# A change to a kernel

A Trainium2 kernel in raw Bass. Each change is traced through the code before it is run; then its result is given, and at the end why.

## The inputs

From the reference program:

~~~python
kernel_name = 'mk_hybrid_d1_jaxref_r8_d2a28d'
~~~

The reference program's inputs, by name, type and shape:

~~~text
L0_attn_a_x: float32 [32, 256, 128]
L0_attn_a_W_qkv: float32 [384, 128]
L0_attn_a_b_qkv: float32 [384]
L0_attn_a_W_out: float32 [128, 128]
L0_attn_a_b_out: float32 [128]
L0_attn_b_Wq: float32 [128, 128]
L0_attn_b_Wk: float32 [128, 128]
L0_attn_b_Wv: float32 [128, 128]
L0_attn_b_Wp: float32 [128, 128]
L0_attn_b_pos_emb_k: float32 [256, 8]
L0_ffn_gate_w: float32 [32, 128]
L0_ffn_gate_bias: float32 [32]
L0_ffn_w_gate: float32 [32, 64, 128]
L0_ffn_w_up: float32 [32, 64, 128]
L0_ffn_w_down: float32 [32, 128, 64]
L0_ffn_sh_gate: float32 [128, 128]
L0_ffn_sh_up: float32 [128, 128]
L0_ffn_sh_down: float32 [128, 128]
~~~

## The kernel

This version passes the check below. Parts that the changes do not touch are left out, as marked.

~~~python
import concourse.bass as bass
from concourse import mybir
from contextlib import ExitStack
BATCH, T, D = 32, 256, 128
P = 128
HALVES = T // P
H = 16
HD = D // H
TOPK = int(T * 0.3)
NE, NI = 32, 64
EB = NE * NI // P
NBLK = EB + 1
NG, GSZ = 8, NE // 8
REL = 128
PAD32 = 32
CH = H // 4
J = 8
A = T // J
HG = 8
VW = HD + 1
EPS = 1e-5
SCALE_A = float(D) ** -0.5
SCALE_B = float(HD) ** -0.5
ROUTED_SCALE = 2.5
GONE = -3.0e38
GONE_BELOW = -2.9e38
class Own:
    def __init__(self, eng, sem):
        self.eng, self.sem, self.n = eng, sem, 0
    def mark(self, ins):
        ins.then_inc(self.sem, 1)
        self.n += 1
        return self.n
    def need(self, n):
        self.eng.wait_ge(self.sem, n)
    def link(self, ins):
        self.need(self.mark(ins))
# ... lines 38 to 43 left out
def build(nc, x, W_qkv, b_qkv, W_out, b_out, Wq, Wk, Wv, Wp, pos, gate_w, gate_bias,
# ... lines 45 to 49 left out
    AX = mybir.AxisListType.X
    ctx = ExitStack()
    with ctx:
        def sb(name, shape, dt=f32):
            return ctx.enter_context(nc.sbuf_tensor(name, shape, dt))
        def sem(name):
            return ctx.enter_context(nc.semaphore(name))
        bank = [ctx.enter_context(nc.psum_tensor(f"bank{i}", [P, 512], f32)) for i in range(8)]
        misc = bank[6:8]
        xres = sb("xres", [P, BATCH * HALVES, D])
        ident = sb("ident", [P, P])
# ... lines 61 to 87 left out
        xn = sb("xn", [P, HALVES, D])
        xT = sb("xT", [P, T])
        mx = sb("mx", [P, HALVES, 8])
# ... lines 91 to 97 stand in the diff
        oT = sb("oT", [P, T])
        sctx = ctx.enter_context(ExitStack())
        def sb_setup(name, shape):
            return sctx.enter_context(nc.sbuf_tensor(name, shape, f32))
        stage = sb_setup("stage", [P, 3, EB, P])
# ... lines 103 to 127 left out
        with nc.Block() as block:
            @block.sync
            def _(sp):
# ... lines 131 to 188 left out
            def _(dve):
# ... lines 190 to 215 left out
                mid = T - J + (J - 1) - REL
# ... lines 217 to 219 left out
                tail = 2 * T + J - mid - 2 * REL
# ... lines 221 to 242 left out
        def sems(tag, names):
            return {n: sem(f"{tag}_{n}") for n in names.split()}
        sctx.close()
        GT = 16
        GROUPS = BATCH * 2
        NB4 = 4
# ... lines 249 to 254 stand in the diff
        q4 = ab("q4", [P, 2, CH, T])
        k4 = ab("k4", [P, 2, CH, T])
        vaug4 = ab("vaug4", [P, 2, HALVES, H, PAD32])
        SS = ab("SS", [P, NB4, GT, T])
        xTc = ab("xTc", [P, T])
        xsum = ab("xsum", [P, 2])
        ktok = ab("ktok", [P, HALVES, D])
        qtok = ab("qtok", [P, HALVES, D])
        qnat = ab("qnat", [P, T])
        gram = ab("gram", [P, D])
        prod = ab("prod", [P, HALVES * H, HD])
        sig = ab("sig", [P, 2, H, HALVES])
        var = ab("var", [P, HALVES * H])
# ... lines 268 to 274 stand in the diff
        shift = ab("shift", [P, GT])
        hi_t = ab("hi_t", [P, 2, GT])
        kk = ab("kk", [P, 2, GT])
# ... lines 278 to 290 stand in the diff
        ring = ab("ring", [P, 4, HALVES, T])
        bnat = ab("bnat", [P, 1])
        bq = ab("bq", [1, D])
        ones128 = ab("ones128", [P, 1])
# ... lines 295 to 301 stand in the diff
        o_all = O[:, 0:HALVES * H * VW].rearrange("p (n w) -> p n w", w=VW)
        def runs(t, lag=0, n=GROUPS):
            return not isinstance(t, int) or 0 <= t - lag < n
        def wait(eng, sm, v):
# ... lines 306 to 313 stand in the diff
            if not isinstance(b, int):
                return b * len(order) + first - sum(max(lag, 0) for lag in order.values()) + list(order).index(what)
            n = first
# ... lines 317 to 322 left out
        def signs(t, what, tiles=GT):
# ... lines 324 to 326 left out
            for c in range(t + 1):
                for o, lag in SIGNS.items():
                    if c == t and o == what:
                        return n + tiles
                    n += GT * (0 <= c - lag < GROUPS)
        def m0_before(b, what):
# ... lines 333 to 338 stand in the diff
            for u in range(4):
                step(u, 0, u)
            with eng.Fori(*BODY) as i:
                for u in range(4):
# ... lines 343 to 349 stand in the diff
            def _(pool):
                own = Own(pool, s["pown"])
                pool.memset(half_p[:, :], 0.5)
                pool.memset(ones128[:, :], 1.0)
                pool.memset(mask_bd[:, :, :], 1.0).then_inc(s["ini"], 1)
                pool.wait_ge(s["ini"], 1)
                pool.affine_select(out=mask_bd[:, :, :], in_=mask_bd[:, :, :], compare_op=ALU.is_ge, fill=0.0, base=0,
                                   pattern=[[-HD, H], [0, HD]], channel_multiplier=1).then_inc(s["ini"], 1)
                pool.iota(iota[:, :, :], [[0, GT], [1, 15]], base=1, channel_multiplier=0,
                          allow_small_or_imprecise_dtypes=True)
                pool.wait_ge(s["ini"], 2)
                pool.affine_select(out=mask_bd[:, :, :], in_=mask_bd[:, :, :], compare_op=ALU.is_ge, fill=0.0, base=HD - 1,
                                   pattern=[[HD, H], [0, HD]], channel_multiplier=-1).then_inc(s["ini"], 1)
                def front(b):
# ... lines 364 to 366 left out
                def guess(b, par):
# ... lines 368 to 372 left out
                    pool.sem_inc(s["u0"], 2)
# ... lines 374 to 376 left out
                def step(t, b, u):
                    par, even = u // 2 % 2, u % 2 == 0
                    bb = t // 2 if isinstance(t, int) else b
                    ahead = not isinstance(bb, int) or 0 <= bb < BATCH - 1
                    def move(k, done, prev, out):
                        wait(pool, s["signs"], signs(t, ("c1", "c2")[k]))
                        kp = kap[:, par, 8 * (u % 2):8 * (u % 2) + 8, :].rearrange("p h i -> p (h i)")
                        pool.sem_inc(s["pgate"], 1)
                        own.link(pool.tensor_scalar(shift[:, :], acc[:, k, u, :], float(T - 2 * TARGET), -0.5 * GAIN[k], ALU.add, ALU.mult))
# ... lines 386 to 404 stand in the diff
            @block.sync
            def _(sp):
                sp.dma_start(bnat[:, :], b_qkv[0:D].rearrange("(n a) -> n a", a=1), allow_slow_non_contiguous=True).then_inc(s["inid"], 16)
                sp.dma_start(bq[:, :], b_qkv[0:D].rearrange("(a n) -> a n", a=1)).then_inc(s["inid"], 16)
                sp.wait_ge(s["inid"], 32)
            @block.tensor
            def _(pe):
                pe.wait_ge(s["ini"], 3)
                pe.wait_ge(s["inid"], 32)
                def use0(n):
                    wait(pe, s["m0c"], n)
                def use1(n):
                    wait(pe, s["m1c"], n)
                def turn_x(b, n):
# ... lines 419 to 422 left out
                    last.then_inc(s["m0"], 1)
# ... lines 424 to 437 left out
                    nc.tensor.matmul(M0[:, 0:T], wqT_a[:, :], xT[:, :], start=True, stop=True).then_inc(s["m0"], 1)
                def k_rows(n):
# ... lines 440 to 443 left out
                def q_rows(n):
# ... lines 445 to 449 left out
                def moments(n):
# ... lines 451 to 454 left out
                def spreads(n):
# ... lines 456 to 463 left out
                wait(pe, s["m0c"], 6)
                for n, f in enumerate((k_rows, q_rows, moments, spreads)):
                    f(n)
                def scores(t, h, u):
                    g = 8 * (u % 2) + h
                    par = u // 2 % 2
                    wait(pe, s["evac"], GT * t + (-2, 0)[h] if h < 2 else GT * t + 2 * h - 4)
# ... lines 471 to 475 left out
                scores(0, 0, 0)
                scores(0, 1, 0)
                def step(t, b, u):
# ... lines 479 to 503 stand in the diff
                        wait(pe, s["oc"], t - 2)
                        use1(m1_before(bb, "n0" if even else "n1"))
                        for i in range(HALVES):
                            for c in range(2):
# ... lines 508 to 514 stand in the diff
                        last.then_inc(s["m0"], 1)
                    def project_o():
                        wait(pe, s["m0c"], m0_before(bb, "oT") + 1)
                        use1(m1_before(bb, "y"))
                        for i in range(HALVES):
                            nc.tensor.matmul(M1[:, i * P:(i + 1) * P], oT[:, i * P:(i + 1) * P], woT[:, :], start=True, stop=False)
                            last = nc.tensor.matmul(M1[:, i * P:(i + 1) * P], ones1[:, :], bo[:, :], start=False, stop=True)
                        last.then_inc(s["m1"], 1)
                    tail = runs(bb, 2, BATCH)
# ... lines 524 to 565 stand in the diff
                own = Own(act, s["aown"])
                act.wait_ge(s["inid"], 32)
                def take_x(n):
                    wait(act, s["m0"], n + 1)
                    own.link(nc.scalar.activation(xT[:, :], M0[:, 0:T], ACT.Copy, accum_out=xsum[:, 0:1]))
                    own.link(nc.scalar.mul(xsum[:, 1:2], xsum[:, 0:1], -1.0 / T))
                    nc.scalar.activation(xTc[:, :], xT[:, :], ACT.Identity, bias=xsum[:, 1:2]).then_inc(s["m0c"], 1)
                def take_q(m, par, n):
                    wait(act, s["m0"], n + 1)
                    for j in range(2):
                        c = 2 * (m % 2) + j
                        if m < 2:
                            last = nc.scalar.activation(q4[:, par, c, :], M0[:, j * T:(j + 1) * T], ACT.Identity, bias=bqk[:, 0, c:c + 1])
# ... lines 579 to 588 stand in the diff
                take_x(0)
                for m in range(4):
# ... lines 591 to 603 stand in the diff
                    front = not isinstance(bb, int) or 0 <= bb < BATCH - 1
                    def count(tt, k, uu, bias, ready, done, part=range(GT)):
                        if part[0] == 0:
                            wait(act, s[ready], tt + 1)
                        for c in part:
# ... lines 609 to 652 stand in the diff
            @block.vector
# ... lines 654 to 659 stand in the diff
                dve.wait_ge(s["ini"], 3)
                def statistics(b):
# ... lines 662 to 671 left out
                def normed(b):
                    dve.wait_ge(s["rstd"], b + 1)
                    for h in range(HALVES):
                        n = V.tensor_scalar(xn[:, h, :], xrow(b, h), mv[:, h, 0:1], rstd[:, h:h + 1], ALU.subtract, ALU.mult)
                    n.then_inc(s["xn"], 1)
                def take_k(n):
                    wait(dve, s["m1"], n + 1)
                    V.tensor_copy(ktok[:, :, :].rearrange("p i d -> p (i d)"), M1[:, 0:T]).then_inc(s["m1c"], 1)
                def take_qr(n):
                    wait(dve, s["m1"], n + 1)
                    V.tensor_copy(qtok[:, :, :].rearrange("p i d -> p (i d)"), M1[:, 0:T]).then_inc(s["m1c"], 1)
                def take_g(n):
                    wait(dve, s["m1"], n + 1)
                    V.tensor_tensor(gram[:, :], M1[:, 0:P], mask_bd[:, :, :].rearrange("p h d -> p (h d)"), ALU.mult).then_inc(s["m1c"], 1)
                def take_mom(b, n):
                    wait(dve, s["m1"], n + 1)
                    wait(dve, s["m1c"], n - 1)
                    V.tensor_tensor(prod[:, :, :].rearrange("p n d -> p (n d)"), M1[:, 0:T], qtok[:, :, :].rearrange("p i d -> p (i d)"),
                                    ALU.mult).then_inc(s["m1c"], 1)
# ... lines 691 to 699 left out
                def step(t, b, u):
                    par, even = u // 2 % 2, u % 2 == 0
                    bb = t // 2 if isinstance(t, int) else b
                    front = not isinstance(bb, int) or 0 <= bb < BATCH - 1
                    tail = runs(bb, 2, BATCH)
                    z1 = (u + 3) % 4
                    z2 = (u + 2) % 4
# ... lines 707 to 712 stand in the diff
                            V.tensor_scalar(SS[:, (u + 1) % 4, c, :], S[h % 3][:, i * T:(i + 1) * T], 1.0, -3.0e38, ALU.mult, ALU.max,
# ... lines 714 to 742 stand in the diff
                        sums = M1[:, :].rearrange("p (i h w) -> p i h w", i=HALVES, h=8)
                        own.link(V.reciprocal(rinv8[:, :, :], sums[:, :, :, HD]))
                        q = 8 * ((u + 1) % 2)
                        V.tensor_tensor(onrm[:, :, :].rearrange("p i (h d) -> p i h d", d=HD)[:, :, q:q + 8, :], sums[:, :, :, 0:HD],
                                        rinv8[:, :, :].unsqueeze(3).to_broadcast([P, HALVES, 8, HD]), ALU.mult).then_inc(s["m1c"], 1)
                        wait(dve, s["m1c"], n1 + 1)
                        dve.sem_inc(s["on"], 1)
                    def check_flags():
                        n1 = m1_before(bb, "f0" if even else "f1")
                        wait(dve, s["m1"], n1 + 1)
                        V.tensor_copy(flags[:, 0:GT], M1[0:1, 0:GT]).then_inc(s["m1c"], 1)
                        wait(dve, s["m1c"], n1 + 1)
# ... lines 755 to 816 stand in the diff
                def redo(dve, V, z):
                    slow = Own(dve, s["slow"])
                    any_failed = dve.value_load(flags[0:1, GT:GT + 1], min_val=0, max_val=P)
                    with dve.If(any_failed > 0):
                        for c in range(GT):
                            failed = dve.value_load(flags[0:1, c:c + 1], min_val=0, max_val=P)
                            with dve.If(failed > 0):
# ... lines 824 to 826 left out
                                for r in range(TOPK // 8 + 1):
                                    slow.link(V.max(mx[:, 0, :], src if r == 0 else w))
# ... lines 829 to 837 stand in the diff
        NBUF = 4
        def xrow(b, h):
# ... lines 840 to 842 left out
        def wait(eng, sm, v):
            if not (isinstance(v, int) and v <= 0):
                eng.wait_ge(sm, v)
        def experts(tag):
# ... lines 847 to 872 left out
            M = bank[3]
# ... lines 874 to 893 left out
            with nc.Block() as block:
                @block.gpsimd
                def _(pool):
# ... lines 897 to 1026 left out
                def _(dve):
# ... lines 1028 to 1031 left out
                        dve.sem_inc(s["gate"], 1)
# ... lines 1033 to 1038 left out
                    def normed(b):
                        dve.wait_ge(s["rstd"], b + 1)
                        for h in range(HALVES):
                            n = V.tensor_scalar(xn[:, h, :], xrow(b, h), mv[:, h, 0:1], rstd[:, h:h + 1], ALU.subtract, ALU.mult)
                        n.then_inc(s["xn"], 1)
# ... lines 1044 to 1131 left out
                    dve.wait_ge(s["yused"], BATCH)
# ... lines 1133 to 1135 left out
        def bb_(name, shape):
            return bctx.enter_context(nc.sbuf_tensor(name, shape, f32))
# ... lines 1138 to 1143 left out
        q1 = bb_("q1", [P, A, HG, J])
# ... lines 1145 to 1147 left out
        qTb = bb_("qTb", [P, 2, J, A])
        kTb = bb_("kTb", [P, 2, T])
        probb = bb_("probb", [P, 4, 2, T])
# ... lines 1151 to 1157 stand in the diff
        PT = bank[4:6]
        O, M = bank[6], bank[7]
        LOADS = 16 * KEYS
# ... lines 1161 to 1164 left out
        WEIGH = {0: (1, 0), 1: (1, 4), 4: (0, 0), 5: (0, 4)}
# ... lines 1166 to 1186 left out
        with nc.Block() as block:
            @block.gpsimd
            def _(pool):
# ... lines 1190 to 1213 left out
            def _(sp):
# ... lines 1215 to 1268 left out
                def weigh(b, par, g, k):
                    if k == 0:
                        pe.wait_ge(s["pt"], UNITS * b + 8 * g + 8)
                        wait(pe, s["oc"], 2 * b + g)
                    hh, t = k // 2, k % 2
                    for c in range(4):
                        h = 4 * hh + c
                        last = nc.tensor.matmul(O[PAD32 * c:PAD32 * (c + 1), hh * P:(hh + 1) * P],
                                                vpad[:, par, t, h, :], pTb[:, g, t, h, :],
                                                start=(t == 0), stop=(t == HALVES - 1), tile_position=(0, PAD32 * c))
                    if k == 2 * HH - 1:
                        last.then_inc(s["pv"], 1)
# ... lines 1281 to 1286 left out
                def turn_o(b, n):
                    pe.wait_ge(s["on"], 2 * b + 2)
                    wait(pe, s["mc"], n)
                    for i in range(HALVES):
                        last = nc.tensor.transpose(M[:, i * P:(i + 1) * P], onrm[:, i, :], ident[:, :])
                    last.then_inc(s["m"], 1)
                def project_o(n):
                    wait(pe, s["mc"], n)
                    for i in range(HALVES):
                        last = nc.tensor.matmul(M[:, i * P:(i + 1) * P], oT[:, i * P:(i + 1) * P], wpT[:, :], start=True, stop=True)
                    last.then_inc(s["m"], 1)
# ... lines 1298 to 1366 left out
                def exponentials(b, u):
                    act.wait_ge(s["nmax"], UNITS * b + u + 1)
                    wait(act, s["pused"], UNITS * b + u - 3)
                    for i in range(2):
                        last = nc.scalar.activation(probb[:, u % 4, i, :], S[u % 4][:, i * T:(i + 1) * T], ACT.Exp,
                                                    bias=nmx[:, u % 4, i:i + 1], scale=1.0)
                    last.then_inc(s["exp"], 1)
                def copy_pt(b, u):
                    p, hg = u // 2, u % 2
                    g, r = p // PER, p % PER
                    act.wait_ge(s["pused"], UNITS * b + u + 1)
                    if r == 0 and hg == 0:
                        wait(act, s["pv"], 2 * b + (g - 1))
                    nc.scalar.copy(pTb[:, g, :, HG * hg:HG * (hg + 1), 4 * J * r:4 * J * (r + 1)],
                                   PT[u % 2][:, :].rearrange("p (t h r) -> p t h r", t=2, h=HG)).then_inc(s["pt"], 1)
# ... lines 1382 to 1422 left out
                    dve.sem_inc(s["gate"], 1)
# ... lines 1424 to 1429 left out
                def normed(b):
                    dve.wait_ge(s["rstd"], b + 1)
                    for h in range(HALVES):
                        n = V.tensor_scalar(xn[:, h, :], xrow(b, h), mv[:, h, 0:1], rstd[:, h:h + 1], ALU.subtract, ALU.mult)
                    n.then_inc(s["xn"], 1)
# ... lines 1435 to 1447 left out
                    dve.sem_inc(s["on"], 1)
# ... lines 1449 to 1518 left out
~~~

## The check

Each version is built for the chip and then run in the instruction-level simulator with its race detector on. The run must end, and the outputs must be finite and agree with the reference within bounds. A version can fail by a data race, a semaphore race, a deadlock, NaN or inf, wrong values, a read of memory that it has not written, or a refusal by the build. The simulator fills memory that was never written with NaN and refuses most reads of bytes that still belong to an earlier tile. The race detector takes semaphore waits and drains, with what follows from them, as order. Queue order serves between TensorE's matmuls and transposes, except in the row-tile case below; on another engine it does not order a compute instruction's write after an earlier compute instruction's read, whatever the distance. It also counts as data races, when nothing orders them, two engines on one PSUM bank and 32-partition quadrant, reads included; two matmuls from different row tiles of one tiling mode into one bank and quadrant; and two Pool instructions in which different Q7 cores both read or both write the same 16 partitions, the cores being counted from each operand's start partition. A wait on an engine's compute instruction covers its earlier compute instructions. Most reads of SBUF or PSUM bytes last written under another tensor's name are refused, padding included.

## Change 1, to the kernel above

~~~diff
--- before.py
+++ after.py
@@ -91,7 +91,8 @@
         mlast = sb("mlast", [P, HALVES, 8])
         nb = sb("nb", [P, 2, HALVES])
         work = sb("work", [P, HALVES, T])
-        prob = sb("prob", [P, 2, HALVES, T])
+        gone = sb("gone", [P, 4, HALVES, T], bf16)
+        minus = sb("minus", [P, P], bf16)
         pT = sb("pT", [P, 2, HALVES, T])
         rinv = sb("rinv", [P, HALVES * H])
         onrm = sb("onrm", [P, HALVES, D])
@@ -249,6 +250,8 @@
         TARGET = TOPK - 8
         Z0, DENS = 0.626, 0.328
         GAIN = (0.7, 0.5)
+        DOWN = 2.0 ** -12
+        STEEP, FAR, APART = 1.0e15, 1.0e20, 1.0 - 2.0 ** -20
         actx = ctx.enter_context(ExitStack())
         def ab(name, shape, dt=f32):
             return actx.enter_context(nc.sbuf_tensor(name, shape, dt))
@@ -268,7 +271,7 @@
         kap = ab("kap", [P, 2, H, HALVES])
         nt0 = ab("nt0", [P, 2, H, HALVES])
         mxs = ab("mxs", [P, NB4, GT])
-        nbs = ab("nbs", [P, NB4, GT])
+        nmx = ab("nmx", [P, NB4, GT])
         acc = ab("acc", [P, 3, NB4, GT])
         nt = ab("nt", [P, 2, GT])
         tmp = ab("tmp", [P, GT])
@@ -278,13 +281,15 @@
         osum = ab("osum", [P, 2, T])
         rinv8 = ab("rinv8", [P, HALVES, 8])
         zt = ab("zt", [P, 2, T])
-        L = ab("L", [P, GT, 16])
+        vraw = ab("vraw", [P, HALVES * H, HD])
+        L = ab("L", [P, 2, GT, 16])
         iota = ab("iota", [P, GT, 15])
         oh = ab("oh", [P, GT, 15])
-        pick = ab("pick", [P, GT, 15])
+        pick = ab("pick", [P, 2, GT, 15])
         nxt = ab("nxt", [P, GT])
         mid = ab("mid", [P, NB4, GT])
         fine = ab("fine", [P, NB4, GT])
+        cut = ab("cut", [P, NB4, GT])
         fail = ab("fail", [P, GT])
         flags = ab("flags", [1, GT + 1], mybir.dt.int32)
         junk = ab("junk", [P, 2, T], mybir.dt.bfloat16)
@@ -295,7 +300,7 @@
         half_p = ab("half_p", [P, HALVES * H])
         mask_bd = ab("mask_bd", [P, H, HD])
         s = sems("a", "mv rstd xn m0 m0c m1 m1c var sig scores evac signs u0 u1 u2 thr failed flag okay "
-                      "exp p pused pt pv on own aown pown slow oc gate pgate upper ini inid")
+                      "diff out pused pt pv on own aown pown slow oc gate pgate upper vput ini inid")
         S = bank[0:3]
         PT = bank[3:5]
         O = bank[5]
@@ -306,8 +311,8 @@
             if not (isinstance(v, int) and v <= 0):
                 eng.wait_ge(sm, v)
         M0, M1 = misc
-        USES = ({"v": 0, "xT": -1, "oT": 2, "q0": -1, "q1": -1, "k0": -1, "k1": -1, "qn": -1},
-                {"f0": 1, "n0": 2, "y": 2, "f1": 1, "n1": 1, "ktok": -1, "qtok": -1, "gram": -1, "mom": -1})
+        USES = ({"v": 0, "xT": -1, "q0": -1, "q1": -1, "k0": -1, "k1": -1, "qn": -1, "oT": 2},
+                {"f0": 1, "n0": 2, "ktok": -1, "qtok": -1, "f1": 1, "gram": -1, "mom": -1, "n1": 1, "y": 2})
         def before(m, b, what):
             order = USES[m]
             first = sum(lag == -1 for lag in order.values())
@@ -333,6 +338,10 @@
             return before(0, b, what)
         def m1_before(b, what):
             return before(1, b, what)
+        HALF = 4
+        def stage(t, u, h):
+            late = 3 if h < HALF else 2
+            return t - late, (u - late) % 4, (h + HALF) % 8
         BODY = (1, BATCH // 2 - 1)
         def schedule(eng, step):
             step(-1, -1, 3)
@@ -343,7 +352,7 @@
                     step(i * 4 + u, i * 2 + u // 2, u)
             for i in (BODY[1], BODY[1] + 1):
                 for u in range(4):
-                    if 4 * i + u <= GROUPS + 2:
+                    if 4 * i + u <= GROUPS + 3:
                         step(4 * i + u, 2 * i + u // 2, u)
         with nc.Block() as block:
             @block.gpsimd
@@ -386,19 +395,42 @@
                         own.link(pool.tensor_tensor(shift[:, :], shift[:, :], kp, ALU.mult))
                         pool.tensor_tensor(out, prev, shift[:, :], ALU.add).then_inc(s[done], 1)
                         pool.wait_ge(s[done], t + 1)
+                    def differences(lag, heads):
+                        if not runs(t, lag):
+                            return
+                        for h in heads:
+                            wait(pool, s["pused"], 8 * (t - lag) + h - 3)
+                            pool.sem_inc(s["pgate"], 1)
+                            for i in range(HALVES):
+                                c = 2 * h + i
+                                last = pool.tensor_scalar(ring[:, h % 4, i, :], SS[:, (u - lag) % 4, c, :], nmx[:, (u - lag) % 4, c:c + 1], DOWN,
+                                                          ALU.add, ALU.mult)
+                            last.then_inc(s["diff"], 1)
                     if runs(t, 1):
                         wait(pool, s["signs"], signs(t - 1, "c3"))
+                        wait(pool, s["failed"], t - 2)
                         pool.sem_inc(s["pgate"], 1)
                         own.mark(pool.tensor_scalar(hi_t[:, u % 2, :], nt[:, 1, :], -1.0, None, ALU.mult))
                         own.link(pool.tensor_scalar(kk[:, u % 2, :], acc[:, 2, (u + 3) % 4, :], -0.5, float(TOPK - T // 2), ALU.mult, ALU.add))
                         pool.sem_inc(s["upper"], 1)
+                    differences(3, (6, 7))
                     if even and ahead:
                         front(bb + 1)
                     if runs(t):
                         move(0, "u1", nt0[:, par, 8 * (u % 2):8 * (u % 2) + 8, :].rearrange("p h i -> p (h i)"), nt[:, 0, :])
+                    if runs(t, 2):
+                        wait(pool, s["okay"], t - 1)
+                    differences(2, (0, 1, 2))
+                    if runs(t):
                         move(1, "u2", nt[:, 0, :], nt[:, 1, :])
                     if not even and ahead:
                         guess(bb + 1, (par + 1) % 2)
+                    differences(2, (3, 4, 5))
+                    if even and runs(bb, 0, BATCH):
+                        wait(pool, s["m0c"], m0_before(bb, "v") + 1)
+                        wait(pool, s["pv"], 8 * (t - 2))
+                        pool.sem_inc(s["pgate"], 1)
+                        pool.tensor_copy(vaug4[:, par, :, :, 0:HD].rearrange("p t h d -> p (t h) d"), vraw[:, :, :]).then_inc(s["vput"], 1)
                     if u == 3:
                         own.end()
                 schedule(pool, step)
@@ -479,25 +511,32 @@
                     even = u % 2 == 0
                     bb = t // 2 if isinstance(t, int) else b
                     front = not isinstance(bb, int) or 0 <= bb < BATCH - 1
-                    if runs(t, 2):
+                    def judged():
                         wait(pe, s["failed"], t - 1)
                         use1(m1_before(bb, "f0" if even else "f1"))
                         nc.tensor.matmul(M1[0:1, 0:GT], ones128[:, :], fail[:, :], start=True, stop=True).then_inc(s["m1"], 1)
-                    def turn(h):
-                        wait(pe, s["p"], 8 * (t - 2) + h + 1)
+                    def turn(g, h):
+                        if not runs(g):
+                            return
+                        wait(pe, s["diff"], 8 * g + h + 1)
+                        wait(pe, s["out"], 8 * g + h + 1)
+                        wait(pe, s["pt"], 8 * g + h - 1)
                         for i in range(HALVES):
                             for k in range(HALVES):
-                                last = nc.tensor.transpose(PT[h % 2][:, k * T + i * P:k * T + (i + 1) * P],
-                                                           prob[:, h % 2, i, k * P:(k + 1) * P], ident[:, :])
+                                o = PT[h % 2][:, k * T + i * P:k * T + (i + 1) * P]
+                                nc.tensor.matmul(o, ring[:, h % 4, i, k * P:(k + 1) * P], ident[:, :], start=True, stop=False)
+                                last = nc.tensor.matmul(o, gone[:, h % 4, i, k * P:(k + 1) * P], minus[:, :], start=False, stop=True)
                         last.then_inc(s["pused"], 1)
-                    def weigh(h):
-                        g = 8 * (u % 2) + h
-                        wait(pe, s["pt"], 8 * (t - 2) + h + 1)
+                    def weigh(g, v, h):
+                        if not runs(g):
+                            return
+                        wait(pe, s["pt"], 8 * g + h + 1)
                         if h == 0:
-                            wait(pe, s["oc"], t - 2)
+                            wait(pe, s["oc"], g)
+                            pe.wait_ge(s["vput"], bb)
                         for k in range(HALVES):
                             last = nc.tensor.matmul(O[PAD32 * (h % 4):PAD32 * (h % 4 + 1), (h // 4) * T:(h // 4 + 1) * T],
-                                                    vaug4[:, (u // 2 + 1) % 2, k, g, :], pT[:, h % 2, k, :],
+                                                    vaug4[:, v // 2, k, 8 * (v % 2) + h, :], pT[:, h % 2, k, :],
                                                     start=(k == 0), stop=(k == HALVES - 1), tile_position=(0, PAD32 * (h % 4)))
                         last.then_inc(s["pv"], 1)
                     def turn_sums():
@@ -508,7 +547,7 @@
                                 last = nc.tensor.transpose(M1[:, (i * 2 + c) * P:(i * 2 + c + 1) * P], osum[:, c, i * P:(i + 1) * P], ident[:, :])
                         last.then_inc(s["m1"], 1)
                     def turn_o():
-                        pe.wait_ge(s["on"], t - 2)
+                        pe.wait_ge(s["on"], 2 * (bb - 1))
                         use0(m0_before(bb, "oT"))
                         for i in range(HALVES):
                             last = nc.tensor.transpose(M0[:, i * P:(i + 1) * P], onrm[:, i, :], ident[:, :])
@@ -524,42 +563,45 @@
                     for h in range(8):
                         if h + 2 < 8 and runs(t, -1):
                             scores(t + 1, h + 2, u + 1)
-                        if runs(t, 2) and h >= 1:
-                            turn(h - 1)
+                        g, v, hh = stage(t, u, h)
+                        if hh >= 1:
+                            turn(g, hh - 1)
+                        else:
+                            turn(t - 3, 7)
+                            weigh(t - 3, (u + 1) % 4, 6)
                         if even:
                             if h == 0 and runs(bb, 0, BATCH):
                                 values(m0_before(bb, "v"))
                             if h == 2 and front:
                                 turn_x(bb + 1, m0_before(bb, "xT"))
-                            if h == 3 and tail:
-                                turn_o()
-                            if h == 5 and tail:
-                                project_o()
                             if front:
                                 for m in ({4: (0, 1), 5: (2,), 6: (3,)}.get(h, ())):
                                     project(m, m0_before(bb, ("q0", "q1", "k0", "k1")[m]))
                                 if h == 7:
                                     queries(m0_before(bb, "qn"))
-                        elif front and 2 <= h <= 5:
-                            if h == 2:
+                        else:
+                            if h == 0 and tail:
+                                turn_o()
+                            if h == 0 and front:
                                 wait(pe, s["m0c"], m0_before(bb, "qn") + 1)
-                            (k_rows, q_rows, moments, spreads)[h - 2](m1_before(bb, ("ktok", "qtok", "gram", "mom")[h - 2]))
-                        if h == 1 and runs(t, 3):
+                            if h in (0, 1, 3, 4) and front:
+                                m = (0, 1, 3, 4).index(h)
+                                (k_rows, q_rows, moments, spreads)[m](m1_before(bb, ("ktok", "qtok", "gram", "mom")[m]))
+                            if h == 6 and tail:
+                                project_o()
+                        if h == 2 and runs(t, 2):
+                            judged()
+                        if h == 5 and runs(t, 3):
                             turn_sums()
-                        if runs(t, 2) and h >= 2:
-                            weigh(h - 2)
+                        if hh >= 2:
+                            weigh(g, v, hh - 2)
+                        elif hh == 0:
+                            weigh(t - 3, (u + 1) % 4, 7)
                     if even and front:
                         wait(pe, s["m0c"], m0_before(bb, "k1") + 1)
-                    if runs(t, 2):
-                        turn(7)
                     if runs(t, -2):
                         scores(t + 2, 0, u + 2)
-                    if runs(t, 2):
-                        weigh(6)
-                    if runs(t, -2):
                         scores(t + 2, 1, u + 2)
-                    if runs(t, 2):
-                        weigh(7)
                 schedule(pe, step)
             @block.scalar
             def _(act):
@@ -579,10 +621,10 @@
                     if m >= 2:
                         last = nc.scalar.copy(k4[:, par, 2 * (m % 2):2 * (m % 2) + 2, :].rearrange("p c t -> p (c t)"), M0[:, :])
                     last.then_inc(s["m0c"], 1)
-                def take_v(slot, n):
+                def take_v(b, n):
                     wait(act, s["m0"], n + 1)
-                    nc.scalar.copy(vaug4[:, slot, :, :, 0:HD].rearrange("p t h d -> p (t h) d"),
-                                   M0[:, 0:T].rearrange("p (n d) -> p n d", d=HD)).then_inc(s["m0c"], 1)
+                    wait(act, s["vput"], b)
+                    nc.scalar.copy(vraw[:, :, :].rearrange("p n d -> p (n d)"), M0[:, 0:T]).then_inc(s["m0c"], 1)
                 def take_qn(n):
                     wait(act, s["m0"], n + 1)
                     nc.scalar.activation(qnat[:, :], M0[:, 0:T], ACT.Identity, bias=bnat[:, 0:1]).then_inc(s["m0c"], 1)
@@ -591,13 +633,22 @@
                     take_q(m, 0, m + 1)
                 take_qn(5)
                 own.end()
-                def exponentials(t, h, u):
-                    wait(act, s["p"], 8 * (t - 2) + h - 3)
+                def outsiders(g, v, h):
+                    if not runs(g):
+                        return
+                    wait(act, s["pused"], 8 * g + h - 3)
                     for i in range(HALVES):
                         c = 2 * h + i
-                        last = nc.scalar.activation(ring[:, h % 4, i, :], SS[:, (u + 2) % 4, c, :], ACT.Exp,
-                                                    bias=nbs[:, (u + 2) % 4, c:c + 1], scale=SCALE_A)
-                    last.then_inc(s["exp"], 1)
+                        last = nc.scalar.activation(gone[:, h % 4, i, :], SS[:, v, c, :], ACT.Relu,
+                                                    bias=cut[:, v, c:c + 1], scale=-STEEP)
+                    last.then_inc(s["out"], 1)
+                def exponentials(g, h):
+                    if not runs(g):
+                        return
+                    wait(act, s["pused"], 8 * g + h + 1)
+                    wait(act, s["pv"], 8 * g + h - 1)
+                    nc.scalar.activation(pT[:, h % 2, :, :].rearrange("p t i -> p (t i)"), PT[h % 2][:, :], ACT.Exp,
+                                         scale=SCALE_A / DOWN).then_inc(s["pt"], 1)
                 def step(t, b, u):
                     par, even = u // 2 % 2, u % 2 == 0
                     bb = t // 2 if isinstance(t, int) else b
@@ -609,44 +660,42 @@
                             wait(act, s["signs"], signs(t, done, c) - 1)
                             nc.scalar.activation(junk[:, c % 2, :], SS[:, uu % 4, c, :], ACT.Sign, bias=bias(c),
                                                  accum_out=acc[:, k, uu % 4, c:c + 1]).then_inc(s["signs"], 1)
-                    if runs(t, 3):
-                        wait(act, s["pv"], 8 * (t - 2))
-                        nc.scalar.copy(osum[:, :, :].rearrange("p c i -> p (c i)"), O[:, :]).then_inc(s["oc"], 1)
-                    def copy_pt(h):
-                        wait(act, s["pused"], 8 * (t - 2) + h + 1)
-                        wait(act, s["pv"], 8 * (t - 2) + h - 1)
-                        nc.scalar.copy(pT[:, h % 2, :, :].rearrange("p t i -> p (t i)"), PT[h % 2][:, :]).then_inc(s["pt"], 1)
                     PASS = (("u0", "c1", lambda c: nt0[:, par, 8 * (u % 2) + c // 2, c % 2:c % 2 + 1]),
                             ("u1", "c2", lambda c: nt[:, 0, c:c + 1]),
                             ("u2", "c3", lambda c: nt[:, 1, c:c + 1]))
                     CUTS = ((0, 6, 11, 16), (0, 5, 11, 16), (0, 5, 10, 16))
                     for h in range(9):
-                        if h < 8 and h > 0 and runs(t, 2):
-                            exponentials(t, h, u)
+                        g, v, hh = stage(t, u, h)
+                        if h < 8 and h != HALF:
+                            outsiders(g, v, hh)
+                        if h == HALF:
+                            exponentials(t - 3, 7)
+                            if runs(t, 2):
+                                wait(act, s["okay"], t - 1)
+                            outsiders(g, v, 0)
                         if runs(t):
                             k, j = h // 3, h % 3
                             ready, done, bias = PASS[k]
                             if h == 0:
                                 wait(act, s["evac"], GT * t + GT)
                             count(t, k, u, bias, ready, done, range(CUTS[k][j], CUTS[k][j + 1]))
-                        if h == 0 and runs(t, 2):
-                            wait(act, s["okay"], t - 1)
-                            exponentials(t, 0, u)
+                        if h < 8 and h != HALF:
+                            exponentials(g, hh - 1)
                         if h == 0 and even and runs(bb, 0, BATCH):
-                            take_v(par, m0_before(bb, "v"))
-                        if h >= 1 and runs(t, 2):
-                            copy_pt(h - 1)
+                            take_v(bb, m0_before(bb, "v"))
                         if even and front:
                             if h == 2:
                                 take_x(m0_before(bb, "xT"))
-                        if even and h == 3 and runs(bb, 2, BATCH):
-                            wait(act, s["m0"], m0_before(bb, "oT") + 1)
-                            nc.scalar.copy(oT[:, :], M0[:, 0:T]).then_inc(s["m0c"], 1)
-                        if even and front:
                             for m in ({4: (0, 1), 5: (2,), 6: (3,)}.get(h, ())):
                                 take_q(m, (par + 1) % 2, m0_before(bb, ("q0", "q1", "k0", "k1")[m]))
                             if h == 7:
                                 take_qn(m0_before(bb, "qn"))
+                        if h == HALF and runs(t, 3):
+                            wait(act, s["pv"], 8 * (t - 2))
+                            nc.scalar.copy(osum[:, :, :].rearrange("p c i -> p (c i)"), O[:, :]).then_inc(s["oc"], 1)
+                        if not even and h == 1 and runs(bb, 2, BATCH):
+                            wait(act, s["m0"], m0_before(bb, "oT") + 1)
+                            nc.scalar.copy(oT[:, :], M0[:, 0:T]).then_inc(s["m0c"], 1)
                     if u == 3:
                         own.end()
                 schedule(act, step)
@@ -654,6 +703,7 @@
             def _(dve):
                 own = Own(dve, s["own"])
                 V = nc.vector
+                own.link(V.tensor_scalar(minus[:, :], ident[:, :], -1.0, None, ALU.mult))
                 va = vaug4[:, :, :, :, :].rearrange("p a t h w -> p (a t h) w")
                 own.link(V.memset(va, 0.0))
                 own.link(V.memset(va[:, :, HD:VW], 1.0))
@@ -707,6 +757,10 @@
                     def evac(h):
                         if not runs(t, -1):
                             return
+                        if h % HALF == 0 and runs(t, 3):
+                            wait(dve, s["diff"], 8 * (t - 3) + h + HALF)
+                            wait(dve, s["out"], 8 * (t - 3) + h + HALF)
+                            dve.sem_inc(s["gate"], 1)
                         wait(dve, s["scores"], 8 * (t + 1) + h + 1)
                         for i in range(HALVES):
                             c = 2 * h + i
@@ -714,29 +768,59 @@
                                             accum_out=mxs[:, (u + 1) % 4, c:c + 1]).then_inc(s["evac"], 1)
                         if h == 7:
                             wait(dve, s["evac"], GT * (t + 1) + GT)
-                            own.mark(V.tensor_scalar(nbs[:, (u + 1) % 4, :], mxs[:, (u + 1) % 4, :], -SCALE_A, None, ALU.mult))
-                    def judge():
-                        V.tensor_scalar(fail[:, :], fine[:, z2, :], -1.0, 1.0, ALU.mult, ALU.add).then_inc(s["failed"], 1)
-                    taken = [0]
-                    def largest(p):
-                        if not runs(t, 1):
+                            own.mark(V.tensor_scalar(nmx[:, (u + 1) % 4, :], mxs[:, (u + 1) % 4, :], -1.0, None, ALU.mult))
+                    def largest(lag, p, between):
+                        if not runs(t, lag):
                             return
-                        if p > 0:
-                            own.need(taken[0])
+                        z, y = (u - lag) % 4, (u - lag + 1) % 2
+                        if own.n:
+                            own.need(own.n)
                         for i in range(2):
                             c = 2 * p + i
-                            n = own.mark(V.scalar_tensor_tensor(zt[:, i, :], SS[:, z1, c, :], hi_t[:, u % 2, c:c + 1], SS[:, z1, c, :],
+                            n = own.mark(V.scalar_tensor_tensor(zt[:, i, :], SS[:, z, c, :], hi_t[:, y, c:c + 1], SS[:, z, c, :],
                                                                 ALU.is_le, ALU.mult))
+                        next(between, None)
                         for i in range(2):
                             own.need(n - 1 + i)
-                            m = own.mark(V.max(L[:, 2 * p + i, 0:8], zt[:, i, :]))
+                            m = own.mark(V.max(L[:, y, 2 * p + i, 0:8], zt[:, i, :]))
+                        next(between, None)
                         for i in range(2):
                             own.need(m - 1 + i)
-                            n = own.mark(V.match_replace(zt[:, i, :], L[:, 2 * p + i, 0:8], zt[:, i, :], GONE))
+                            n = own.mark(V.match_replace(zt[:, i, :], L[:, y, 2 * p + i, 0:8], zt[:, i, :], GONE))
+                        next(between, None)
                         for i in range(2):
                             own.need(n - 1 + i)
-                            m = own.mark(V.max(L[:, 2 * p + i, 8:16], zt[:, i, :]))
-                        taken[0] = m
+                            m = own.mark(V.max(L[:, y, 2 * p + i, 8:16], zt[:, i, :]))
+                        next(between, None)
+                    def picks():
+                        if not runs(t, 2):
+                            return
+                        y = (u + 1) % 2
+                        hot = own.mark(V.tensor_tensor(oh[:, :, :], iota[:, :, :], kk[:, y, :].unsqueeze(2).to_broadcast([P, GT, 15]), ALU.is_equal))
+                        yield
+                        own.need(own.n)
+                        first = own.mark(V.tensor_tensor(pick[:, 0, :, :], oh[:, :, :], L[:, y, :, 0:15], ALU.mult))
+                        second = own.mark(V.tensor_tensor(pick[:, 1, :, :], oh[:, :, :], L[:, y, :, 1:16], ALU.mult))
+                        above = own.mark(V.tensor_tensor(fine[:, z2, :], L[:, y, :, 0], hi_t[:, y, :], ALU.is_lt))
+                        yield
+                        own.need(second)
+                        mids = own.mark(V.tensor_reduce(mid[:, z2, :], pick[:, 0, :, :], AX, ALU.add))
+                        nexts = own.mark(V.tensor_reduce(nxt[:, :], pick[:, 1, :, :], AX, ALU.add))
+                        yield
+                        own.need(nexts)
+                        between = own.mark(V.tensor_tensor(cut[:, z2, :], nxt[:, :], mid[:, z2, :], ALU.add))
+                        own.need(between)
+                        apart = own.mark(V.scalar_tensor_tensor(nxt[:, :], mid[:, z2, :], APART, nxt[:, :], ALU.mult, ALU.is_gt))
+                        yield
+                        own.need(apart)
+                        own.mark(V.tensor_scalar(cut[:, z2, :], cut[:, z2, :], 0.5 * STEEP, None, ALU.mult))
+                        positive = own.mark(V.scalar_tensor_tensor(tmp[:, :], mid[:, z2, :], 1.0e-6, nxt[:, :], ALU.is_gt, ALU.mult))
+                        yield
+                        own.need(positive)
+                        both = own.mark(V.tensor_tensor(fine[:, z2, :], fine[:, z2, :], tmp[:, :], ALU.mult))
+                        yield
+                        own.need(both)
+                        V.tensor_scalar(fail[:, :], fine[:, z2, :], -1.0, 1.0, ALU.mult, ALU.add).then_inc(s["failed"], 1)
                     def normalise():
                         n1 = m1_before(bb, "n0" if even else "n1")
                         wait(dve, s["m1"], n1 + 1)
@@ -755,62 +839,42 @@
                         own.link(V.tensor_reduce(flags[:, GT:GT + 1], flags[:, 0:GT], AX, ALU.max))
                         redo(dve, V, z2)
                         dve.sem_inc(s["okay"], 1)
-                    def probabilities(h):
-                        if not runs(t, 2):
-                            return
-                        wait(dve, s["exp"], 8 * (t - 2) + h + 1)
-                        wait(dve, s["pused"], 8 * (t - 2) + h - 1)
-                        for i in range(HALVES):
-                            c = 2 * h + i
-                            n = V.scalar_tensor_tensor(prob[:, h % 2, i, :], SS[:, z2, c, :], mid[:, z2, c:c + 1], ring[:, h % 4, i, :],
-                                                       ALU.is_ge, ALU.mult)
-                        n.then_inc(s["p"], 1)
                     if even and front:
                         statistics(bb + 1)
-                    if runs(t, 2):
-                        judge()
+                    chosen = picks()
                     for h in range(8):
                         evac(h)
-                        if h == 0 and runs(t, 1):
+                        if h == 0:
+                            next(chosen, None)
+                            largest(2, 7, iter(()))
+                            next(chosen, None)
+                        if h == 1:
+                            next(chosen, None)
+                        if h == 1 and runs(t, 1):
                             wait(dve, s["upper"], t)
-                        if h == 0 and runs(t, 1):
                             dve.sem_inc(s["gate"], 1)
-                            largest(0)
-                        if h == 0 and runs(t, 2):
+                        if h == 3 and runs(t, 2):
                             check_flags()
-                        if h == 1 and even and front:
-                            normed(bb + 1)
-                        if h >= 1:
-                            probabilities(h - 1)
-                            largest(h)
-                        if h == 1 and runs(t, 3):
+                        if h == 6 and runs(t, 3):
                             normalise()
                         if front and not even:
-                            if h in (2, 3, 4):
-                                (take_k, take_qr, take_g)[h - 2](m1_before(bb, ("ktok", "qtok", "gram")[h - 2]))
+                            if h in (1, 2, 4):
+                                m = (1, 2, 4).index(h)
+                                (take_k, take_qr, take_g)[m](m1_before(bb, ("ktok", "qtok", "gram")[m]))
                             elif h == 5:
                                 take_mom(bb + 1, m1_before(bb, "mom"))
-                        if h == 6 and even and tail:
+                        if h == 7 and not even and tail:
                             wait(dve, s["m1"], m1_before(bb, "y") + 1)
                             for i in range(HALVES):
                                 n = V.tensor_tensor(xrow(bb - 2, i), xrow(bb - 2, i), M1[:, i * P:(i + 1) * P], ALU.add)
                             n.then_inc(s["m1c"], 1)
-                    if runs(t, 1):
-                        own.need(own.n)
-                        n = own.mark(V.tensor_tensor(oh[:, :, :], iota[:, :, :], kk[:, u % 2, :].unsqueeze(2).to_broadcast([P, GT, 15]), ALU.is_equal))
-                        probabilities(7)
-                        own.need(n)
-                        own.link(V.tensor_tensor(pick[:, :, :], oh[:, :, :], L[:, :, 0:15], ALU.mult))
-                        n = own.mark(V.tensor_reduce(mid[:, z1, :], pick[:, :, :], AX, ALU.add))
-                        own.mark(V.tensor_tensor(fine[:, z1, :], L[:, :, 0], hi_t[:, u % 2, :], ALU.is_lt))
-                        own.need(n)
-                        own.link(V.tensor_tensor(pick[:, :, :], oh[:, :, :], L[:, :, 1:16], ALU.mult))
-                        own.link(V.tensor_reduce(nxt[:, :], pick[:, :, :], AX, ALU.add))
-                        own.link(V.tensor_tensor(nxt[:, :], nxt[:, :], mid[:, z1, :], ALU.is_lt))
-                        own.link(V.scalar_tensor_tensor(tmp[:, :], mid[:, z1, :], 0.0, nxt[:, :], ALU.is_gt, ALU.mult))
-                        own.link(V.tensor_tensor(fine[:, z1, :], fine[:, z1, :], tmp[:, :], ALU.mult))
-                    else:
-                        probabilities(7)
+                        if h >= 1:
+                            largest(1, h - 1, chosen if h <= 2 else iter(()))
+                        if h == 2:
+                            for _ in chosen:
+                                pass
+                        if h == 1 and even and front:
+                            normed(bb + 1)
                     if u == 3:
                         dve.sem_inc(s["gate"], 1)
                         own.end()
@@ -829,9 +893,9 @@
                                     if r == TOPK // 8:
                                         slow.link(V.memset(mx[:, 0, TOPK % 8:8], GONE))
                                     slow.link(V.match_replace(w, mx[:, 0, :], src if r == 0 else w, GONE))
-                                slow.link(V.tensor_scalar(w, w, GONE_BELOW, -1.0e30, ALU.is_gt, ALU.mult))
+                                slow.link(V.tensor_scalar(w, w, GONE_BELOW, -FAR, ALU.is_gt, ALU.mult))
                                 slow.link(V.tensor_tensor(src, src, w, ALU.add))
-                                slow.link(V.memset(mid[:, z, c:c + 1], -1.0e29))
+                                slow.link(V.memset(cut[:, z, c:c + 1], -0.5 * FAR * STEEP))
                                 dve.sem_clear(s["slow"])
                 schedule(dve, step)
         actx.close()
@@ -1151,7 +1215,7 @@
         pTb = bb_("pTb", [P, HALVES, HALVES, H, P])
         osumb = bb_("osumb", [P, HALVES, HH, P])
         rinvb = bb_("rinvb", [P, H])
-        nmx = bb_("nmx", [P, 4, 2])
+        nmx = bb_("nmxb", [P, 4, 2])
         scr = nc.dram_tensor("q_rows", (2, H, HD, J, A), f32, kind="Internal").ap()
         s = sems("b", "mv rstd xn m mc q1 scw qd qz scores nmax exp pused pt pv oc on ini own pown gate turned")
         S = bank[0:4]
~~~

### Trace

1. The hunks in order.
- `prob` goes; `gone` (bf16, 4 slots) and `minus` (bf16) come. Constants `DOWN`, `STEEP`, `FAR`, `APART` are added.
- `nbs` becomes `nmx`. `vraw` and `cut` are new, and `L` and `pick` are doubled.
- Semaphores `exp`, `p` become `diff`, `out`, and `vput` is new. `USES` is reordered, `stage` is added, and the schedule runs to `GROUPS + 3`.
- Pool gains `differences` and the `vaug4` copy. PE `turn` becomes two matmuls, and `weigh`, `judged`, `turn_o`, `project_o` move.
- ACT gains `outsiders`; `exponentials` now reads PSUM. DVE gains the `picks` generator and `largest(2, 7)`; `redo` writes `cut`. Phase b renames to `nmxb`.

2. Space. `prob` was 2·2·256·4 = 4096 B; `gone` is 4·2·256·2 = 4096 B and `minus` 256 B. Phase a adds about 1024 (L) + 960 (pick) + 1024 (vraw) + 256 (cut), roughly 3.3 KB. The printed phase-a tensors (SS 65536, xres 32768, q4, k4, vaug4 and ring 8192 each, and smaller ones) leave wide room, but hidden ones prevent a total. Where `bf16` is bound lies in lines left out.

3. Do the `M1` counts match the issue order? PE even: f0 at h=2, n0 at h=5. PE odd: ktok 0, qtok 1, f1 2, gram 3, mom 4, n1 5, y 6. DVE even: f0 at 3, n0 at 6; odd: 1, 2, 3, 4, 5, 6, 7 in the same order. `USES[1]` lists exactly that. Lags: f0 at even t=2..64 gives bb 1..32, lag 1; n0 at t=4..66 gives bb 2..33, lag 2; n1 at t=3..65 gives lag 1; y at t=5..67 gives lag 2. The last step is 4·16+3 = 67 = GROUPS+3, so y of batch 31 is issued. `take_mom` waits n-1, which covers all but gram, so qtok is in.

4. `M0`: even v, xT, q0..qn; odd oT (PE h=0, ACT h=1). The order agrees on both engines. `turn_o` waits `on` ≥ 2(bb-1): batch bb-2 ends with group 2bb-3, normalised at step 2bb, h=6, count 2bb-2. Equal. `onrm` is rewritten at step 2bb+1, h=6, only after `m1` from `turn_sums`, which is later on PE than `turn_o`.

5. Ring and `gone` slots. The writers wait `pused` 8g+h-3, which is head h-4 turned. `turn` waits `diff` and `out` 8g+h+1, and `pt` 8g+h-1 (exp of head h-2 has read PT). `exponentials` waits `pused` 8g+h+1 and `pv` 8g+h-1 (weigh of head h-2 has read pT). Two slots each, so these fit.

6. Is `SS` overwritten too early? At step t, `evac(0)` writes group t+1 over group t-3 and waits `diff`, `out` ≥ 8(t-3)+4; heads 0..3 were served at step t-1. `evac(4)` waits 8(t-3)+8. At t=3: 4, then 8. `nmx` is rewritten at h=7, after the second wait. `cut[z2]` replaces group t-6, long covered. The DVE's own reads in `largest` are marked and waited there, and those in `redo` go through `slow.link`.

7. `picks`: next #1 hot, #2 pick/above (after `largest(2, 7)`), #3 the reductions, #4..#7 inside `largest(1, 0)`, ending in `failed`. `own.need(own.n)` before #2's reads covers L of p=7. For t=65 `largest(1, …)` returns at once, and `for _ in chosen` at h=2 drains the rest. Every read after write inside has a need: second, nexts, between, apart, positive, both. `cut`'s scaling precedes `positive`, so it is complete before `okay`.

8. `kk` and `hi_t`: at step t Pool overwrites index u%2, last used for group t-3. `failed` reached t-2 when that group was judged, and Pool waits `failed` t-2. The `mark` before `link` is covered by the same wait before `upper`.

9. `vaug4`: Pool copies batch bb at even t after `pv` 8(t-2), so the slot's batch bb-2 (groups t-4, t-3) is weighed. PE waits `vput` ≥ bb before weighing group t-2 of batch bb-1, at both parities; at t=2 that is 1, from Pool step 0. `take_v` waits `vput` ≥ b before it rewrites `vraw`. Are the DVE memsets ordered before the Pool copy? `scores(1, 2)` on PE waits evac 16 before `values(…)`, and the `m0`, `m0c` chain follows. Ordered.

10. Could the interleaving deadlock? A middle step t: ACT h=0 needs turn(t-3,3) from PE h=0, whose diff came at Pool step t-1. PE h=3 turn(6) needs Pool's start of step t, which waits signs c3 of t-1 and pused 8(t-3)+3 and +4, both earlier. DVE h=3 `check_flags` needs `judged` at PE h=2, which needs exps that ACT issues at h=0 and 1. ACT h=4 does exp(t-3,7) before its `okay` wait, and PE turns head 7 before its h=4 projections.

11. On even steps PE's `project(1)` needs ACT's take of q0. That follows ACT's `okay` and `count`, and both precede the osum copy that waits for weigh 7. On odd steps `spreads` needs `take_g` at DVE h=4, behind `evac(4)`, which needs `out` of head 7 at ACT h=3. Pool's move 1 comes after `differences(2, (0, 1, 2))`, whose last wait is turn(t-3,6), PE h=3. No cycle closes.

12. The tail: t=66 has `differences(3, (6, 7))` for group 63, exp(63,7) and weigh(63,7) at h=4, osum at pv 512, `turn_sums` with oc 64. At t=67 there are only `turn_o` and `project_o`. At t=-1, g is negative and `runs` is false.

13. PSUM accumulation in `turn`: each 128-column piece does start=True, then stop, before the next opens. The Trainium skill's PSUM page says a later first matmul clears bits over the bank's touched quadrants and not data, so closed pieces survive. ring.T @ ident minus gone.T is the wanted transpose. Is a bf16 pair after an fp32 pair in one group refused? Each matmul has matching operands and an fp32 output; nothing printed forbids it.

14. Values. A kept element has gone = 0, and the exp scale 0.0884·4096 restores the exponent. A dropped one has a gap of at least about 1e-6·2^-21 = 5e-13; times 1e15 and 362 it is about 1.7e5, so exp gives 0. Rounding at 6e-8 relative lies under the half gap 4.8e-7. After `redo`: 1e35 - 0.5e35 = 5e34, times 362 = 1.8e37, below the fp32 limit; kept elements see -0.5e35, giving 0. `mid` ≤ 1e-6 or a missing one-hot leads to `redo`. No inf, no NaN.

15. `minus` is linked on DVE at the start and reaches PE through `okay` and `diff`. ACT and Pool see `cut` and `nmx` through `okay` ≥ t-1, whose inc follows a need past both writes. The narrow bf16 output goes to SBUF, not PSUM. Pool touches no PSUM in the new lines.

16. Weighing: no fault was found. The riskiest access is `evac` overwriting SS of group t-3 while Pool and ACT still serve it; `wait(dve, s["diff"], 8 * (t - 3) + h + HALF)` and its `out` twin close it. What remains is in unseen lines (`bf16`, `own.end`, the space total). The forecast is that the version passes.

Verdict before the run: it passes the check (chance of passing: 79 in 100).

### Result

The version passed the check. It also gave the right result on a Trainium2 chip.

## Why change 1 passed

A near version deadlocked:

~~~text
DeadlockException: Deadlock detected!
simulate(): machine quiescent with 24 timeline(s) still parked — deadlock:
  Core 0: ACT waits for PE, PE waits for ACT.
  The program has branches, so an instruction said to be still to come may never run.
  Core 0: ACT is stuck at I-4307 (TensorCopy, kernel.py:684): a_pv (Sem134) is 15 and must be >= 16. PE I-1707 (Matmult, kernel.py:538) adds 1 on each pass of its loop, and PE is stuck in that loop at I-1817; 85 more instructions would add to it.
  Core 0: PE is stuck at I-1817 (Matmult, kernel.py:459): a_m0c (Sem115) is 22 and must be >= 23. ACT I-4167 (TensorCopy, kernel.py:627) adds 1 on each pass of its loop, a
~~~

From that version to this one:

~~~diff
--- before.py
+++ after.py
@@ -680,7 +680,4 @@
                                 wait(act, s["evac"], GT * t + GT)
                             count(t, k, u, bias, ready, done, range(CUTS[k][j], CUTS[k][j + 1]))
-                        if h == HALF and runs(t, 3):
-                            wait(act, s["pv"], 8 * (t - 2))
-                            nc.scalar.copy(osum[:, :, :].rearrange("p c i -> p (c i)"), O[:, :]).then_inc(s["oc"], 1)
                         if h < 8 and h != HALF:
                             exponentials(g, hh - 1)
@@ -694,4 +691,7 @@
                             if h == 7:
                                 take_qn(m0_before(bb, "qn"))
+                        if h == HALF and runs(t, 3):
+                            wait(act, s["pv"], 8 * (t - 2))
+                            nc.scalar.copy(osum[:, :, :].rearrange("p c i -> p (c i)"), O[:, :]).then_inc(s["oc"], 1)
                         if not even and h == 1 and runs(bb, 2, BATCH):
                             wait(act, s["m0"], m0_before(bb, "oT") + 1)
~~~

The easiest place to break is an even step at `h == HALF`, where ACT and PE serve each other twice. PE at `h=4` runs `project(0)` and `project(1)` before the `elif hh == 0` branch issues `weigh(t - 3, (u + 1) % 4, 7)`. `project(1)` reuses `M0` and so needs ACT's take of q0. The osum copy needs that last weigh, through `wait(act, s["pv"], 8 * (t - 2))`. ACT runs its queue in order, so `take_q` has to come before the osum copy, and in the passing version it does.

The near version had the copy ahead of `take_q`. Its message fits t=4. ACT wants `a_pv` at 8·(4-2) = 16 and has 15, so the eighth weigh of group 1 is missing. PE wants `a_m0c` at 23 and has 22. From `USES[0]`, batch 2 starts at 2·8+6-2 = 20 (v), then xT 21, q0 22, q1 23, so PE is stopped before q1 with q0 not yet taken. The `a_m0c` part of the message is cut short, but the counts agree. The rule comes from the code's own waits and the message: an in-order queue cannot reach the later `take_q`. The two moved hunks are the only difference.

The trace in hindsight. The forecast was right. Step 11 decided it: `project(1)` needs the take of q0, and both it and the take precede the osum copy that waits for weigh 7.

One false detail: step 10 says `judged` "needs exps that ACT issues at h=0 and 1". `turn(5)` waits `pt` 8g+4, which is head 3's exp at ACT h=0. What it needs from ACT h=1 is `outsiders` of head 5, for `out` 8g+6. The conclusion stands.

The pass settles the doubts about left-out lines: the binding of `bf16`, `own.end` and the space total. It also settles that the build takes the fp32 and bf16 matmul pair in one group. Step 11's `spreads` wait on `take_g` also rested on left-out lines.

To carry over. When a copy out of PSUM moves within an in-order queue, list what the other engine must issue before the awaited increment, and check that none of it needs a later instruction of the same queue. Do this for even and odd steps separately where their extra work differs.
